# A change to a kernel

A Trainium2 kernel in raw Bass. Each change is traced through the code before it is run; then its result is given, and at the end why.

## The inputs

From the reference program:

~~~python
kernel_name = 'mk_gnn_preln_d1_gnn_r32_d2c505'
_drawn_inputs = setup_inputs
def setup_inputs(seed: int=0):
    np.random.seed(seed)
    _w = jnp.asarray
    def _rec_inputs():
        import jax
        import jax.numpy as jnp
        _gk = jax.random.key(seed)
        x = -0.0003713 + 1 * jax.random.normal(jax.random.fold_in(_gk, 1), (50000, 128), jnp.float32)
        src = jax.random.randint(jax.random.fold_in(_gk, 2), (25000,), 0, 50000, jnp.int32)
        dst = jnp.minimum((50000 * jax.random.uniform(jax.random.fold_in(_gk, 3), (25000,)) ** 2.0).astype(jnp.int32), 49999)
        _o = jnp.argsort(dst, stable=True)
        src = src[_o]
        dst = dst[_o]
        edge_attr_128 = 5.93493e-05 + 1.00006 * jax.random.normal(jax.random.fold_in(_gk, 11), (25000, 128), jnp.float32)
        return (x, src, dst, edge_attr_128)
    x, src, dst, edge_attr_128 = _rec_inputs()
    def _L0_gnn_setup():
        import jax, jax.numpy as jnp
        import numpy as np
        N_NODES = 3125
        N_EDGES = 18750
        D = 128
        H = 256
        LN_EPS = 1e-05
        key = jax.random.key(seed)
        ks = jax.random.split(key, 8)
        x = jax.random.normal(ks[0], (N_NODES, D), dtype=jnp.float32)
        edge_index = jax.random.randint(ks[1], (2, N_EDGES), 0, N_NODES, dtype=jnp.int64)
        edge_attr = jax.random.normal(ks[2], (N_EDGES, D), dtype=jnp.float32)
        s1 = 1.0 / np.sqrt(H)
        s2 = 1.0 / np.sqrt(H)
        W1 = jax.random.uniform(ks[3], (H, H), jnp.float32, -s1, s1)
        b1 = jax.random.uniform(ks[4], (H,), jnp.float32, -s1, s1)
        W2 = jax.random.uniform(ks[5], (H, D), jnp.float32, -s2, s2)
        b2 = jax.random.uniform(ks[6], (D,), jnp.float32, -s2, s2)
        ln_gamma = jnp.ones((D,), jnp.float32)
        ln_beta = jnp.zeros((D,), jnp.float32)
        return {'x': x, 'edge_index': edge_index, 'edge_attr': edge_attr, 'W1': W1, 'b1': b1, 'W2': W2, 'b2': b2, 'ln_gamma': ln_gamma, 'ln_beta': ln_beta}
    _L0_gnn_all = _L0_gnn_setup()
    _L0_gnn_in = {k: v for k, v in _L0_gnn_all.items() if k in ('W1', 'b1', 'W2', 'b2', 'ln_gamma', 'ln_beta')}
    del _L0_gnn_all
    return {'x': x, 'src': src, 'dst': dst, 'edge_attr_128': edge_attr_128, 'L0_gnn_W1': _L0_gnn_in['W1'], 'L0_gnn_b1': _L0_gnn_in['b1'], 'L0_gnn_W2': _L0_gnn_in['W2'], 'L0_gnn_b2': _L0_gnn_in['b2'], 'L0_gnn_ln_gamma': _L0_gnn_in['ln_gamma'], 'L0_gnn_ln_beta': _L0_gnn_in['ln_beta']}
def setup_inputs(seed=0):
    import zlib
    import numpy as np
    out = dict(_drawn_inputs(seed))
    spreads = {'L0_gnn_ln_gamma': (1.0, 0.2), 'L0_gnn_ln_beta': (0.0, 0.1)}
    factors = {}
    for name, (base, spread) in spreads.items():
        noise = np.random.default_rng([zlib.crc32(name.encode()), seed]).standard_normal(out[name].shape)
        drawn = base * np.exp(spread * noise) if base else spread * noise
        out[name] = jnp.asarray(drawn.astype(out[name].dtype))
    for name, factor in factors.items():
        out[name] = (out[name] * factor).astype(out[name].dtype)
    return out
~~~

## The kernel

This version passes the check below. Parts that the changes do not touch are left out, as marked.

~~~python
from contextlib import ExitStack
import concourse.bass as bass
from concourse import mybir
F32 = mybir.dt.float32
F32R = mybir.dt.float32r
F16 = mybir.dt.float16
BF16 = mybir.dt.bfloat16
I32 = mybir.dt.int32
U32 = mybir.dt.uint32
ALU = mybir.AluOpType
ACT = mybir.ActivationFunctionType
AX = mybir.AxisListType
P = 128
TILES = 8
HALF = TILES // 2
BLOCK = P * TILES
RING = 3
X_RING = 6
X_AHEAD = 4
EPS = 1e-5
STREAMS = 4
PAIRS = 2
CAP = P // PAIRS
BIG = 128.0
BATCH = 7
UNROLL = 4 * BATCH
LAG_TABLE = 2 * BATCH
DVE_RANKS = (2, 9, 16)
LAG_DVE_RANK = 4
TURN_BLOCKS = 6
RSQRT_SEED = 0x5F3759DF
NEWTON = 3
OUTSIDE = 1 << 20
class Turn:
    def __init__(self, engine, i):
        self.engine, self.i, self.known = engine, i, {}
    def times(self, factor):
        if factor not in self.known:
            self.known[factor] = self.engine.snap(self.i * factor)
        return self.known[factor]
class Item:
    def __init__(self, n, stride=0, turn=None):
        self.n, self.stride, self.turn = n, stride, turn
    def plus(self, d):
        return Item(self.n + d, self.stride, self.turn)
    def ring(self, size):
        assert self.stride % size == 0
        return self.n % size
    def number(self, factor=1, more=0):
        fixed = factor * self.n + more
        return self.turn.times(factor * self.stride) + fixed if self.turn else fixed
    def group(self, size, factor=1, more=0):
        assert self.stride % size == 0
        fixed = factor * (self.n // size) + more
        return self.turn.times(factor * self.stride // size) + fixed if self.turn else fixed
    def exists(self, count):
        return self.turn is not None or 0 <= self.n < count
    def is_number(self, n):
        return self.turn is None and self.n == n
class Block(Item):
    @property
    def j(self):
        return self.ring(RING)
    @property
    def xj(self):
        return self.ring(X_RING)
    def x_lap(self, factor, more=0):
        return self.group(X_RING, factor, more)
    def plus(self, d):
        return Block(self.n + d, self.stride, self.turn)
    def lap(self, factor, more=0):
        return self.group(RING, factor, more)
    def half(self, c, factor=1, more=0):
        return self.number(2 * factor, factor * c + more)
def at_least(engine, semaphore, value, apart=None):
    if isinstance(value, int):
        if value > 0:
            engine.wait_ge(semaphore, value)
    else:
        engine.wait_ge(semaphore, value)
        if apart is not None:
            engine.sem_inc(apart)
def gnn_layer(nc, x, src, edge_attr, W1, b1, W2, b2, gamma, beta, out):
    nodes, D = x.shape
    edges = edge_attr.shape[0]
    H = W1.shape[1]
    assert D == P and H == 2 * P and nodes % TILES == 0
    NB = -(-nodes // BLOCK)
    LAST_ROWS = (nodes - (NB - 1) * BLOCK) // TILES
    NT = NB * TILES
    EC = -(-edges // P)
    FULL = edges // EC
    REST = edges - FULL * EC
    TURNS = EC // UNROLL
    FIRST_BLOCKS = 3
    assert all((place + LAG_DVE_RANK) % BATCH == BATCH - 1 for place in DVE_RANKS)
    assert EC % UNROLL == 0 and UNROLL % STREAMS == 0 and NT <= 512
    HEAD = 2
    LOOP_TURNS = (NB - 1 - HEAD - X_AHEAD) // TURN_BLOCKS
    TAIL = HEAD + LOOP_TURNS * TURN_BLOCKS
    GROUP = max(n for n in range(1, 129) if edges % n == 0)
    with ExitStack() as ctx:
        def sb(name, shape, dt):
            return ctx.enter_context(nc.sbuf_tensor(name, shape, dt))
        def psum(name, shape, dt=F32):
            return ctx.enter_context(nc.psum_tensor(name, shape, dt))
        def sem(name):
            return ctx.enter_context(nc.semaphore(name))
        spill = nc.dram_tensor("spill", (NB * BLOCK, D), F32, kind="Internal").ap()
# ... lines 110 to 112 left out
        before = sb("before", [P, P], F16)
# ... lines 114 to 160 left out
        w2sum = sb("w2sum", [P, 2], F32)
        b1c = sb("b1c", [P, 2], F32)
        b2f = sb("b2f", [P, D], F32)
        b2c = sb("b2c", [P, D], F32)
        b2sum = sb("b2sum", [P, 1], F32)
        b2p = [sb(f"b2p{i}", [P, D], BF16) for i in range(3)]
        b2r = [sb(f"b2r{i}", [P, D], F32) for i in range(2)]
        b2rows = sb("b2rows", [P, HALF, D], BF16)
        gammas = sb("gammas", [P, D], F32)
        betas = sb("betas", [P, D], F32)
        X = [sb(f"X{j}", [P, TILES, D], F32) for j in range(X_RING)]
        H0 = [sb(f"H0{j}", [P, TILES, D], F32) for j in range(RING)]
        R = [sb(f"R{j}", [P, TILES, D], F32) for j in range(RING)]
        G = [sb(f"G{j}", [P, TILES, D], F32) for j in range(RING)]
        HOT = [sb(f"HOT{j}", [P, TILES, P], F32) for j in range(RING)]
        gather_rows = [sb(f"gather_rows{j}", [P, TILES], U32) for j in range(RING)]
        hi = [sb(f"hi{c}", [P, 2, HALF * P], F32R) for c in range(2)]
        lo = [sb(f"lo{c}", [P, 2, HALF * P], F32R) for c in range(2)]
        S = [sb(f"S{c}", [P, 2, HALF * P], F32) for c in range(2)]
        T = [sb(f"T{c}", [P, HALF, D], F32) for c in range(2)]
        stats = [sb(f"stat{i}", [P, TILES, 6], F32) for i in range(2)]
        msum = sb("msum", [P, TILES], F32)
# ... lines 183 to 188 left out
        guess_off = sb("guess_off", [P, 2 * TILES], F32)
        rstd = [sb(f"rstd{j}", [P, 2 * TILES], F32) for j in range(RING)]
        shift = [sb(f"shift{j}", [P, TILES], F32) for j in range(RING)]
        meansq = [sb(f"meansq{j}", [P, TILES], F32) for j in range(RING)]
        junk_sq = sb("junk_sq", [P, 2, TILES, D], BF16)
        za = psum("za", [P, 2, HALF * P])
# ... lines 195 to 197 left out
        counts = [pre[0][:], pre[1][:], za[:, 0, :], za[:, 1, :]]
        src_loaded, weights_loaded = sem("src_loaded"), sem("weights_loaded")
        src_filled, slots_iota, late_const = sem("src_filled"), sem("slots_iota"), sem("late_const")
        pool_const, dve_const = sem("pool_const"), sem("dve_const")
        dve_step = sem("dve_step")
        w1h_ready, row_sums_ready, weights_ready = sem("w1h_ready"), sem("row_sums_ready"), sem("weights_ready")
        tile_hot, slot_step, slot_hot = sem("tile_hot"), sem("slot_step"), sem("slot_hot")
        counted, ranked, slot_free = sem("counted"), sem("ranked"), sem("slot_free")
        ranked_dve, totals_done, excess_known = sem("ranked_dve"), sem("totals_done"), sem("excess_known")
        counts_done, counts_copied = sem("counts_done"), sem("counts_copied")
        words_copied, words_placed = [sem(f"words_copied{i}") for i in range(PAIRS)], sem("words_placed")
        spill_known, slots_ready = sem("spill_known"), sem("slots_ready")
        pool_step = sem("pool_step")
        spill_zeroed, spill_added = sem("spill_zeroed"), sem("spill_added")
        rows_named = sem("rows_named")
        x_loaded = [sem(f"x_loaded{j}") for j in range(X_RING)]
        stored = [sem(f"stored{j}") for j in range(RING)]
        gathered = [[sem(f"gathered{j}{c}") for c in range(2)] for j in range(RING)]
        bn_done, small, powers_done = sem("bn_done"), sem("small"), sem("powers_done")
        h0_done, turn_done, hot_done, agg_done = sem("h0_done"), sem("turn_done"), sem("hot_done"), sem("agg_done")
        hi_done, lo_done = sem("hi_done"), sem("lo_done")
        pre_done, silu_done, y_done = sem("pre_done"), sem("silu_done"), sem("y_done")
        squares_done = sem("squares_done")
        xb_done, r_done, t_done, out_done = sem("xb_done"), sem("r_done"), sem("t_done"), sem("out_done")
        sp_passed, pool_passed = sem("sp_passed"), sem("pool_passed")
        def run_blocks(engine, step):
            for n in range(HEAD):
                step(Block(n))
            with engine.Fori(0, LOOP_TURNS) as i:
                turn = Turn(engine, i)
                for n in range(HEAD, HEAD + TURN_BLOCKS):
                    step(Block(n, TURN_BLOCKS, turn))
            for n in range(TAIL, NB):
                step(Block(n))
        def run_columns(engine, step, lag):
            for n in range(UNROLL):
                step(Item(n))
            with engine.Fori(0, TURNS - 1) as i:
                turn = Turn(engine, i)
                for n in range(UNROLL, 2 * UNROLL):
                    step(Item(n, UNROLL, turn))
            for n in range(EC, EC + lag):
                step(Item(n))
        def earlier(column, places, more=0):
            before_it = sum(place < column.ring(UNROLL) for place in places)
            return column.group(UNROLL, len(places), before_it + more)
        ACT_RANKS = [place for place in range(UNROLL) if place not in DVE_RANKS]
        block = ctx.enter_context(nc.Block())
        @block.sync
        def _(sp):
            sp.wait_ge(src_filled, 1)
            sp.dma_start(srci[0:FULL, :], src[0:FULL * EC].rearrange("(p c) -> p c", c=EC)).then_inc(src_loaded, 16)
            sp.dma_start(srci[FULL:FULL + 1, 0:REST],
                         src[FULL * EC:edges].rearrange("(p c) -> p c", p=1)).then_inc(src_loaded, 16)
            sp.dma_start(w1f[:], W1.rearrange("(k p) h -> p k h", p=P)).then_inc(weights_loaded, 16)
            sp.dma_start(w2f[:], W2.rearrange("(k p) d -> p k d", p=P)).then_inc(weights_loaded, 16)
            sp.dma_start(b1c[:], b1.rearrange("(k p) -> p k", p=P),
                         allow_slow_non_contiguous=True).then_inc(weights_loaded, 16)
            sp.dma_start(gammas[:], gamma.partition_broadcast(P)).then_inc(weights_loaded, 16)
            sp.dma_start(betas[:], beta.partition_broadcast(P)).then_inc(weights_loaded, 16)
            sp.dma_start(b2f[:], b2.partition_broadcast(P)).then_inc(weights_loaded, 16)
            def load(b):
                at_least(sp, h0_done, b.half(0, 1, 2 - 2 * X_RING), apart=sp_passed)
                at_least(sp, xb_done, b.half(0, 1, 2 - 2 * X_RING), apart=sp_passed)
                rows = LAST_ROWS if b.is_number(NB - 1) else P
                sp.dma_start(X[b.xj][0:rows], x[bass.ds(b.number(BLOCK), rows * TILES), :]
                             .rearrange("(p t) d -> p t d", t=TILES)).then_inc(x_loaded[b.xj], 16)
            def store(b):
                at_least(sp, out_done, b.half(0, 1, 2), apart=sp_passed)
                rows = LAST_ROWS if b.is_number(NB - 1) else P
                sp.dma_start(out[bass.ds(b.number(BLOCK), rows * TILES), :]
                             .rearrange("(p t) d -> p t d", t=TILES), R[b.j][0:rows]).then_inc(stored[b.j], 16)
            for n in range(X_AHEAD):
                load(Block(n))
            def step(b):
                if b.plus(X_AHEAD).exists(NB):
                    load(b.plus(X_AHEAD))
                if not b.is_number(0):
                    store(b.plus(-1))
            run_blocks(sp, step)
            last = Block(NB - 1)
            to = out[(NB - 1) * BLOCK:nodes, :].rearrange("(p t) d -> p t d", t=TILES)
            for c in range(2):
                s = slice(c * HALF, (c + 1) * HALF)
                sp.wait_ge(out_done, last.half(c, 1, 1))
                sp.dma_start(to[:, s, :], R[last.j][0:LAST_ROWS, s, :]).then_inc(stored[last.j], 16)
            for j in range(RING):
                sp.wait_ge(stored[j], 16 * (len(range(j, NB, RING)) + (j == last.j)))
        @block.gpsimd
        def _(pool):
            nc.gpsimd.memset(srci[:], OUTSIDE).then_inc(src_filled, 1)
            nc.gpsimd.memset(ident[:], 0.0).then_inc(pool_step, 1)
            nc.gpsimd.memset(before[:], 1.0).then_inc(pool_step, 1)
            pool.wait_ge(pool_step, 2)
            nc.gpsimd.affine_select(out=ident[:], in_=ident[:], compare_op=ALU.not_equal, fill=1.0, base=0,
                                    pattern=[[-1, P]], channel_multiplier=1).then_inc(pool_step, 1)
            nc.gpsimd.affine_select(out=before[:], in_=before[:], compare_op=ALU.is_gt, fill=0.0, base=0,
                                    pattern=[[1, P]], channel_multiplier=-1).then_inc(pool_step, 1)
            pool.wait_ge(pool_step, 4)
            nc.gpsimd.affine_select(out=before[:], in_=before[:], compare_op=ALU.not_equal, fill=BIG, base=0,
                                    pattern=[[-1, P]], channel_multiplier=1).then_inc(pool_step, 1)
# ... lines 299 to 316 left out
            steps = [5]
            def link(instruction):
                steps[0] += 1
                instruction.then_inc(pool_step, 1)
                pool.wait_ge(pool_step, steps[0])
            pool.wait_ge(weights_loaded, 16 * 6)
            pool.wait_ge(row_sums_ready, 1)
            nc.gpsimd.tensor_scalar(out=b2r[0][:], in0=b2f[:], scalar1=float(D), scalar2=b2sum[:],
                                    op0=ALU.mult, op1=ALU.subtract)
# ... lines 326 to 336 left out
            for i in range(3):
                row = slice(32 * i, 32 * i + 1)
                for t in range(HALF):
                    done = nc.gpsimd.tensor_copy(b2rows[row, t, :], b2p[i][row, :])
            link(done)
            pool.wait_ge(w1h_ready, 1)
            nc.gpsimd.tensor_tensor(out=w1l[:], in0=w1f[:], in1=w1h[:].bitcast(F32),
                                    op=ALU.subtract).then_inc(weights_ready, 1)
            pool.wait_ge(spill_known, 1)
            flag = pool.value_load(spilled_i[0:1, 0:1], min_val=0, max_val=1)
            with pool.If(flag != 0):
                pool.wait_ge(late_const, 1)
                rows_zeroed = P * TILES
                with pool.Fori(0, NB) as n:
                    pool.dma_start(spill[bass.ds(n * rows_zeroed, rows_zeroed), :]
                                   .rearrange("(p t) d -> p t d", t=TILES), G[0][:]).then_inc(spill_zeroed, 16)
                pool.wait_ge(spill_zeroed, 16 * NB)
                with pool.Fori(0, edges // GROUP) as g:
                    first = pool.snap(g * GROUP)
                    with pool.Fori(0, GROUP) as i:
                        node = pool.value_load(src[bass.ds(first + i, 1)].rearrange("(a b) -> a b", a=1),
                                               min_val=0, max_val=nodes - 1)
                        pool.dma_start(spill[bass.ds(node, 1), :], edge_attr[bass.ds(first + i, 1), :],
                                       accum_op=ALU.add).then_inc(spill_added, 16)
                        at_least(pool, spill_added, i * 16 + 16, apart=pool_passed)
                    pool.dma_reset(range(spill_added.num, spill_added.num + 1))
                    pool.sem_clear(spill_added)
            def gather(b, c):
                at_least(pool, rows_named, b.number(1, 1), apart=pool_passed)
                def rows_from(source, last):
                    for t in range(c * HALF, (c + 1) * HALF):
                        nc.gpsimd.indirect_dma_start(
                            G[b.j][:, t, :], None, source,
                            bass.IndirectOffsetOnAxis(ap=gather_rows[b.j][:, t:t + 1], axis=0),
                            bounds_check=last, oob_is_err=False).then_inc(gathered[b.j][c], 16)
                with pool.If(flag != 0):
                    rows_from(spill, NB * BLOCK - 1)
                with pool.If(flag == 0):
                    rows_from(edge_attr, edges - 1)
            pool.wait_ge(late_const, 1)
            for n in range(2):
                for c in range(2):
                    gather(Block(n), c)
            def step(b):
                if b.plus(2).exists(NB):
                    for c in range(2):
                        gather(b.plus(2), c)
            run_blocks(pool, step)
        @block.scalar
        def _(act):
            act.wait_ge(dve_const, 1)
            nc.scalar.activation(warm[:], neg_big[:], ACT.Silu)
            def rank_of(column):
                if column.is_number(2 * BATCH - 1):
                    act.wait_ge(weights_loaded, 16 * 6)
                    nc.scalar.copy(w1h[:], w1f[:]).then_inc(w1h_ready, 1)
                if column.ring(UNROLL) in DVE_RANKS:
                    return
                s = column.ring(STREAMS)
                act.wait_ge(counted, column.number(1, 1))
                nc.scalar.activation(junk_rank[:, s, :], counts[s][:, 0:NT], ACT.Relu, bias=neg_big[:],
                                     accum_out=rank[:, bass.ds(column.number(), 1)]).then_inc(ranked, 1)
            run_columns(act, rank_of, 0)
            act.wait_ge(counts_done, 1)
# ... lines 401 to 408 left out
            def normalise(b, c):
                act.wait_ge(powers_done, b.number(1, 1))
                at_least(act, turn_done, b.half(c, 1, 1 - 2 * RING))
                at_least(act, r_done, b.half(c, 1, 1 - 2 * RING))
                for t in range(c * HALF, (c + 1) * HALF):
                    done = nc.scalar.activation(H0[b.j][:, t, :], X[b.xj][:, t, :], ACT.Relu,
                                                bias=shift[b.j][:, t:t + 1], scale=rstd[b.j][:, t:t + 1])
                done.then_inc(h0_done, 1)
            def split_high(b, c):
                act.wait_ge(turn_done, b.half(c, 1, 1))
                at_least(act, pre_done, b.half(c, 2, -2))
                nc.scalar.copy(hi[c][:, 0, :], za[:, 0, :])
                act.wait_ge(agg_done, b.half(c, 1, 1))
                nc.scalar.copy(hi[c][:, 1, :], za[:, 1, :]).then_inc(hi_done, 1)
            def silu(b, c):
                for m in range(2):
                    act.wait_ge(pre_done, b.half(c, 2, m + 1))
                    at_least(act, y_done, b.half(c, 1, -1))
                    nc.scalar.activation(S[c][:, m, :], pre[m][:], ACT.Silu, bias=b1c[:, m:m + 1]).then_inc(silu_done, 1)
            def squares(b, c):
                p = b.ring(2)
                act.wait_ge(y_done, b.half(c, 1, 1))
                for t in range(HALF):
                    done = nc.scalar.activation(junk_sq[:, p, c * HALF + t, :], y[2 * p + c][:, t * D:(t + 1) * D], ACT.Square,
                                                scale=float(D) ** -0.5,
                                                accum_out=meansq[b.j][:, c * HALF + t:c * HALF + t + 1])
                done.then_inc(squares_done, 1)
# ... lines 436 to 438 left out
            def step(b):
                for c in range(2):
                    silu(b, c)
                    ahead = b.plus(1) if c else b
                    if ahead.exists(NB):
                        split_high(ahead, 1 - c)
                    if b.is_number(0) and c == 0:
                        normalise(b.plus(1), 0)
                    if b.plus(1 + c).exists(NB):
                        normalise(b.plus(1 + c), 1 - c)
                    squares(b, c)
            run_blocks(act, step)
        @block.tensor
        def _(pe):
# ... lines 453 to 459 left out
            def column_step(column):
# ... lines 461 to 470 left out
                if column.exists(EC):
                    pe.wait_ge(tile_hot, column.number(1, 1))
                    nc.tensor.matmul(counts[column.ring(STREAMS)][:, 0:NT], before[:],
                                     hot_tile[:, column.ring(UNROLL), :], **add).then_inc(counted, 1)
                if late.exists(EC):
                    pe.wait_ge(slot_hot, late.group(BATCH, 1, 1))
                    nc.tensor.matmul(table[late.ring(PAIRS)][:, 0:NT],
                                     hot_slot[:, late.ring(UNROLL)].rearrange("p w r -> p (w r)"),
                                     hot_tile[:, late.ring(UNROLL), :], **add).then_inc(slot_free, 1)
            run_columns(pe, column_step, LAG_TABLE)
            for i in range(PAIRS):
# ... lines 482 to 490 left out
            def turn_h(b, c):
                pe.wait_ge(h0_done, b.half(c, 1, 1))
                at_least(pe, hi_done, b.half(c))
                at_least(pe, lo_done, b.half(c))
                for t in range(HALF):
                    done = nc.tensor.transpose(za[:, 0, t * P:(t + 1) * P], H0[b.j][:, c * HALF + t, :], ident[:])
                done.then_inc(turn_done, 1)
            def sum_edges(b, c):
                pe.wait_ge(gathered[b.j][c], b.lap(16 * HALF, 16 * HALF))
                pe.wait_ge(hot_done, b.half(c, 1, 1))
                for t in range(HALF):
                    done = nc.tensor.matmul(za[:, 1, t * P:(t + 1) * P], G[b.j][:, c * HALF + t, :],
                                            HOT[b.j][:, c * HALF + t, :], start=True, stop=True)
                done.then_inc(agg_done, 1)
# ... lines 505 to 517 left out
            def layer2(b, c):
                place = y[2 * b.ring(2) + c]
                if b.is_number(1):
                    pe.wait_ge(slots_ready, 2)
                at_least(pe, t_done, b.half(c, 1, -3))
                nc.tensor.matmul(place[:], ones16[:], b2rows[:].rearrange("p t d -> p (t d)"), start=True, stop=False)
                pe.wait_ge(silu_done, b.half(c, 2, 2))
                for t in range(HALF):
                    for m in range(2):
                        done = nc.tensor.matmul(place[:, t * D:(t + 1) * D], S[c][:, m, t * P:(t + 1) * P],
                                                w2c[:, m, :], start=False, stop=(t == HALF - 1 and m == 1))
                done.then_inc(y_done, 1)
# ... lines 530 to 533 left out
            def step(b):
                for c in range(2):
                    layer1(b, c)
                    ahead = b.plus(1) if c else b
                    if ahead.exists(NB):
                        turn_h(ahead, 1 - c)
                        sum_edges(ahead, 1 - c)
                    layer2(b, c)
            run_blocks(pe, step)
        @block.vector
        def _(dve):
            steps = [0]
            def link(instruction):
                steps[0] += 1
                instruction.then_inc(dve_step, 1)
                dve.wait_ge(dve_step, steps[0])
# ... lines 550 to 557 left out
            nc.vector.tensor_scalar(out=others[:], in0=before[:], scalar1=-1.0, scalar2=1.0,
                                    op0=ALU.mult, op1=ALU.add).then_inc(dve_const, 1)
            dve.wait_ge(src_loaded, 32)
            def bits(dst, a, s1, o1, s2, o2):
                return nc.vector.tensor_scalar(out=dst[:], in0=a[:], scalar1=s1, scalar2=s2, op0=o1, op1=o2)
            shr, shl, band = ALU.logical_shift_right, ALU.logical_shift_left, ALU.bitwise_and
            bits(tmp_a, srci, 10, shr, 3, shl)
            link(bits(tmp_b, srci, TILES - 1, band, None, ALU.bypass))
            link(nc.vector.tensor_tensor(out=tile_of[:], in0=tmp_a[:], in1=tmp_b[:], op=ALU.add))
            bits(tmp_a, srci, 3, shr, P - 1, band)
            link(bits(tmp_b, edge_no, 15, band, 7, shl))
            nc.vector.tensor_tensor(out=word[:, :, 1], in0=tmp_a[:], in1=tmp_b[:], op=ALU.add)
            link(bits(tmp_c, edge_no, 4, shr, None, ALU.bypass))
            link(nc.vector.tensor_scalar(out=word[:, :, 0], in0=tmp_c[:], scalar1=1.0, scalar2=None, op0=ALU.add))
            def statistics(b, t):
                if t == 0:
                    dve.wait_ge(x_loaded[b.xj], b.x_lap(16, 16))
                    at_least(dve, powers_done, b.number(1, -1))
                done = nc.vector.bn_stats(stats[b.ring(2)][:, t, :], X[b.xj][:, t, :])
                if t == TILES - 1:
                    done.then_inc(bn_done, 1)
            SMALLS = 4 + 3 * NEWTON
            def powers(b):
                count = [0]
                def link_small(instruction):
                    count[0] += 1
                    instruction.then_inc(small, 1)
                    place = count[0] - 1
                    if place == 0 and b.exists(NB) and not b.is_number(0):
                        name_rows(b)
                        one_hots(b, 0)
                    if 1 <= place <= TILES and b.plus(1).exists(NB):
                        statistics(b.plus(1), place - 1)
                    if b.plus(-1).exists(NB) and not b.is_number(1):
                        if place in (TILES + 1, TILES + 2):
                            x_plus_beta(b.plus(-1), place - TILES - 1)
                        if place == TILES + 3:
                            residual(b.plus(-1), 0)
                    dve.wait_ge(small, b.number(SMALLS, count[0]))
                stat = stats[b.ring(2)]
                at_least(dve, powers_done, b.number())
                if b.exists(NB):
                    dve.wait_ge(bn_done, b.number(1, 1))
                    nc.vector.tensor_tensor(out=msum[:], in0=stat[:, :, 1], in1=stat[:, :, 4], op=ALU.add)
                    nc.vector.scalar_tensor_tensor(out=m2[:], in0=stat[:, :, 2], scalar=EPS * D, in1=stat[:, :, 5],
                                                   op0=ALU.add, op1=ALU.add)
                link_small(nc.vector.tensor_tensor(out=mdif[:], in0=stat[:, :, 1], in1=stat[:, :, 4],
                                                   op=ALU.subtract))
                link_small(nc.vector.scalar_tensor_tensor(out=mdd[:], in0=mdif[:], scalar=0.25, in1=mdif[:],
                                                          op0=ALU.mult, op1=ALU.mult))
                at_least(dve, squares_done, b.half(0, 1, 2 - 2 * RING))
                nc.vector.tensor_scalar(out=var[:, TILES:], in0=meansq[b.j][:], scalar1=EPS, scalar2=None, op0=ALU.add)
                link_small(nc.vector.scalar_tensor_tensor(out=var[:, 0:TILES], in0=m2[:], scalar=1.0 / D, in1=mdd[:],
                                                          op0=ALU.mult, op1=ALU.add))
                link_small(nc.vector.tensor_scalar(out=guess[0][:].bitcast(I32), in0=var[:].bitcast(I32), scalar1=-0.5,
                                                   scalar2=float(RSQRT_SEED), op0=ALU.mult, op1=ALU.add))
                for i in range(NEWTON):
                    now = guess[i % 2]
                    then = rstd[b.j] if i == NEWTON - 1 else guess[(i + 1) % 2]
                    link_small(nc.vector.scalar_tensor_tensor(out=guess_sq[:], in0=now[:], scalar=-0.5, in1=now[:],
                                                              op0=ALU.mult, op1=ALU.mult))
                    link_small(nc.vector.tensor_tensor(out=guess_off[:], in0=guess_sq[:], in1=var[:], op=ALU.mult))
                    link_small(nc.vector.scalar_tensor_tensor(out=then[:], in0=guess_off[:], scalar=1.5, in1=now[:],
                                                              op0=ALU.add, op1=ALU.mult))
                nc.vector.scalar_tensor_tensor(out=shift[b.j][:], in0=msum[:], scalar=-0.5, in1=rstd[b.j][:, 0:TILES],
                                               op0=ALU.mult, op1=ALU.mult).then_inc(powers_done, 1)
            def rank_of(column):
                at_least(dve, ranked_dve, earlier(column, DVE_RANKS))
                dve.wait_ge(counted, column.number(1, 1))
                nc.vector.scalar_tensor_tensor(
                    out=junk_rank_dve[:], in0=counts[column.ring(STREAMS)][:, 0:NT], scalar=-BIG, in1=zeros_rank[:],
                    op0=ALU.add, op1=ALU.max,
                    accum_out=rank[:, bass.ds(column.number(), 1)]).then_inc(ranked_dve, 1)
            def column_step(column):
                if column.exists(EC):
                    dve.wait_ge(slot_free, column.number(1, 1))
                    nc.vector.tensor_scalar(out=hot_tile[:, column.ring(UNROLL), :], in0=iota_tile[:],
                                            scalar1=tile_of[:, bass.ds(column.number(), 1)], scalar2=None,
# ... lines 636 to 659 left out
                if column.is_number(2 * BATCH - 1):
                    dve.wait_ge(weights_loaded, 16 * 6)
                    nc.vector.tensor_reduce(out=b2sum[:], in_=b2f[:], axis=AX.X, op=ALU.add)
                    nc.vector.tensor_reduce(out=w2sum[:], in_=w2f[:], axis=AX.X,
                                            op=ALU.add).then_inc(row_sums_ready, 1)
                if column.is_number(EC):
                    for t in range(TILES):
# ... lines 667 to 669 left out
            for s in range(PAIRS):
                nc.vector.tensor_tensor(out=total[:, s, :], in0=counts[s][:, 0:NT], in1=counts_last[:, s, :],
                                        op=ALU.add).then_inc(totals_done, 1)
            dve.wait_ge(slot_free, EC + UNROLL)
            nc.vector.tensor_copy(words[:, 0, :], table[0][:, 0:NT]).then_inc(words_copied[0], 1)
# ... lines 675 to 682 left out
            def slot_tables(lo, hi):
# ... lines 684 to 687 left out
                nc.vector.tensor_scalar(out=empty[:, at], in0=slot_word[0][:, at], scalar1=0.0,
                                        scalar2=float(1 << 17), op0=ALU.is_equal, op1=ALU.mult)
                link(nc.vector.tensor_scalar(out=edge16[:, at], in0=slot_word[0][:, at], scalar1=-1.0, scalar2=16.0,
                                             op0=ALU.add, op1=ALU.mult))
                nc.vector.tensor_scalar(out=w2hi[:, at], in0=w2i[:, at], scalar1=7, scalar2=None, op0=shr,
                                        op1=ALU.bypass)
                link(nc.vector.tensor_scalar(out=w2lo[:, at], in0=w2i[:, at], scalar1=P - 1, scalar2=None, op0=band,
                                             op1=ALU.bypass))
                nc.vector.tensor_tensor(out=edge_f[:, at], in0=edge16[:, at], in1=w2hi[:, at], op=ALU.add)
                link(nc.vector.tensor_tensor(out=slot_node[:, at], in0=empty[:, at], in1=w2lo[:, at], op=ALU.add))
                link(nc.vector.tensor_tensor(out=edge_f[:, at], in0=edge_f[:, at], in1=empty[:, at], op=ALU.add))
                nc.vector.tensor_scalar(out=slot_node[:, at], in0=slot_node[:, at], scalar1=kept[:],
                                        scalar2=own_slot[:], op0=ALU.mult, op1=ALU.add)
                nc.vector.scalar_tensor_tensor(out=slot_edge[:, at], in0=edge_f[:, at], scalar=kept[:],
                                               in1=own_part[:, at], op0=ALU.mult, op1=ALU.add).then_inc(slots_ready, 1)
            dve.wait_ge(words_placed, 2)
            slot_tables(0, FIRST_BLOCKS * TILES)
            def name_rows(b):
                if b.is_number(FIRST_BLOCKS):
                    dve.wait_ge(slots_ready, 2)
                at_least(dve, agg_done, b.half(0, 1, 2 - 2 * RING))
                nc.vector.tensor_copy(gather_rows[b.j][:],
                                      slot_edge[:, bass.ds(b.number(TILES), TILES)]).then_inc(rows_named, 1)
            def x_plus_beta(b, c):
                dve.wait_ge(x_loaded[b.xj], b.x_lap(16, 16))
                at_least(dve, stored[b.j], b.lap(16))
                s = slice(c * HALF, (c + 1) * HALF)
                nc.vector.tensor_tensor(out=R[b.j][:, s, :], in0=X[b.xj][:, s, :],
                                        in1=betas[:].unsqueeze(1).to_broadcast([P, HALF, D]),
                                        op=ALU.add).then_inc(xb_done, 1)
            def one_hots(b, c):
                at_least(dve, agg_done, b.half(0, 1, 2 - 2 * RING))
                nc.vector.tensor_tensor(
                    out=HOT[b.j][:, c * HALF:(c + 1) * HALF, :],
                    in0=iota_node[:].unsqueeze(1).to_broadcast([P, HALF, P]),
                    in1=slot_node[:, bass.ds(b.number(TILES, c * HALF), HALF)].unsqueeze(2).to_broadcast([P, HALF, P]),
                    op=ALU.is_equal).then_inc(hot_done, 1)
            def split_low(b, c):
                dve.wait_ge(hi_done, b.half(c, 1, 1))
                at_least(dve, pre_done, b.half(c, 2, -2))
                nc.vector.tensor_tensor(out=lo[c][:], in0=za[:], in1=hi[c][:].bitcast(F32),
                                        op=ALU.subtract).then_inc(lo_done, 1)
            def residual(b, c):
                dve.wait_ge(xb_done, b.half(c, 1, 1))
                dve.wait_ge(h0_done, b.half(c, 1, 1))
                s = slice(c * HALF, (c + 1) * HALF)
                nc.vector.tensor_tensor(out=R[b.j][:, s, :], in0=H0[b.j][:, s, :], in1=R[b.j][:, s, :],
                                        op=ALU.add).then_inc(r_done, 1)
            def scale(b, c):
                dve.wait_ge(powers_done, b.number(1, 1 + RING))
                at_least(dve, out_done, b.half(c, 1, -1))
                for t in range(HALF):
                    n = TILES + c * HALF + t
                    done = nc.vector.scalar_tensor_tensor(
                        out=T[c][:, t, :], in0=y[2 * b.ring(2) + c][:, t * D:(t + 1) * D],
                        scalar=rstd[b.j][:, n:n + 1], in1=gammas[:], op0=ALU.mult, op1=ALU.mult)
                done.then_inc(t_done, 1)
            def result(b, c):
                dve.wait_ge(t_done, b.half(c, 1, 1))
                dve.wait_ge(r_done, b.half(c, 1, 1))
                s = slice(c * HALF, (c + 1) * HALF)
                nc.vector.tensor_tensor(out=R[b.j][:, s, :], in0=T[c][:], in1=R[b.j][:, s, :],
                                        op=ALU.add).then_inc(out_done, 1)
            dve.wait_ge(slots_ready, 1)
            name_rows(Block(0))
            one_hots(Block(0), 0)
            powers(Block(0))
            one_hots(Block(0), 1)
            split_low(Block(0), 0)
            powers(Block(1))
            one_hots(Block(1), 1)
            for c in range(2):
                x_plus_beta(Block(0), c)
            for c in range(2):
                residual(Block(0), c)
            def step(b):
                split_low(b, 1)
                powers(b.plus(2))
                if b.plus(1).exists(NB):
                    split_low(b.plus(1), 0)
                if b.is_number(0):
                    slot_tables(FIRST_BLOCKS * TILES, NT)
                else:
                    for c in range(2):
                        scale(b.plus(-1), c)
                    for c in range(2):
                        result(b.plus(-1), c)
                if b.plus(2).exists(NB):
                    one_hots(b.plus(2), 1)
                if b.plus(1).exists(NB):
                    residual(b.plus(1), 1)
            run_blocks(dve, step)
            powers(Block(NB + 2))
            for c in range(2):
                scale(Block(NB - 1), c)
                result(Block(NB - 1), c)
_INS = ['x', 'src', 'edge_attr_128', 'L0_gnn_W1', 'L0_gnn_b1', 'L0_gnn_W2', 'L0_gnn_b2', 'L0_gnn_ln_gamma',
        'L0_gnn_ln_beta']
def kernel(**inputs):
# ... lines 787 to 792 left out
    for name in _INS:
        a = _np.ascontiguousarray(inputs[name])
        arrays[f"in_{name}_dram"] = a
        args.append(nc.dram_tensor(f"in_{name}_dram", a.shape, _mybir.dt.from_np(a.dtype), kind="ExternalInput").ap())
    shape = _np.asarray(inputs['x']).shape
    args.append(nc.dram_tensor("out_dram", shape, _mybir.dt.float32, kind="ExternalOutput").ap())
# ... lines 799 to 802 left out
~~~

## The check

Each version is built for the chip and then run in the instruction-level simulator with its race detector on. The run must end, and the outputs must be finite and agree with the reference within bounds. A version can fail by a data race, a semaphore race, a deadlock, NaN or inf, wrong values, a read of memory that it has not written, or a refusal by the build. The simulator fills memory that was never written with NaN and refuses most reads of bytes that still belong to an earlier tile. The race detector takes semaphore waits and drains, with what follows from them, as order. Queue order serves between TensorE's matmuls and transposes, except in the row-tile case below; on another engine it does not order a compute instruction's write after an earlier compute instruction's read, whatever the distance. It also counts as data races, when nothing orders them, two engines on one PSUM bank and 32-partition quadrant, reads included; two matmuls from different row tiles of one tiling mode into one bank and quadrant; and two Pool instructions in which different Q7 cores both read or both write the same 16 partitions, the cores being counted from each operand's start partition. A wait on an engine's compute instruction covers its earlier compute instructions. Most reads of SBUF or PSUM bytes last written under another tensor's name are refused, padding included.

## Change 1, to the kernel above

~~~diff
--- before.py
+++ after.py
@@ -167,7 +167,7 @@
         b2r = [sb(f"b2r{i}", [P, D], F32) for i in range(2)]
         b2rows = sb("b2rows", [P, HALF, D], BF16)
         gammas = sb("gammas", [P, D], F32)
-        betas = sb("betas", [P, D], F32)
+        betas = sb("betas", [P, TILES, D], F32)
         X = [sb(f"X{j}", [P, TILES, D], F32) for j in range(X_RING)]
         H0 = [sb(f"H0{j}", [P, TILES, D], F32) for j in range(RING)]
         R = [sb(f"R{j}", [P, TILES, D], F32) for j in range(RING)]
@@ -211,6 +211,9 @@
         spill_zeroed, spill_added = sem("spill_zeroed"), sem("spill_added")
         rows_named = sem("rows_named")
         x_loaded = [sem(f"x_loaded{j}") for j in range(X_RING)]
+        r_loaded = [sem(f"r_loaded{j}") for j in range(RING)]
+        beta_added = [sem(f"beta_added{j}") for j in range(RING)]
+        betas_spread = sem("betas_spread")
         stored = [sem(f"stored{j}") for j in range(RING)]
         gathered = [[sem(f"gathered{j}{c}") for c in range(2)] for j in range(RING)]
         bn_done, small, powers_done = sem("bn_done"), sem("small"), sem("powers_done")
@@ -218,7 +221,7 @@
         hi_done, lo_done = sem("hi_done"), sem("lo_done")
         pre_done, silu_done, y_done = sem("pre_done"), sem("silu_done"), sem("y_done")
         squares_done = sem("squares_done")
-        xb_done, r_done, t_done, out_done = sem("xb_done"), sem("r_done"), sem("t_done"), sem("out_done")
+        r_done, t_done, out_done = sem("r_done"), sem("t_done"), sem("out_done")
         sp_passed, pool_passed = sem("sp_passed"), sem("pool_passed")
         def run_blocks(engine, step):
             for n in range(HEAD):
@@ -254,11 +257,10 @@
             sp.dma_start(b1c[:], b1.rearrange("(k p) -> p k", p=P),
                          allow_slow_non_contiguous=True).then_inc(weights_loaded, 16)
             sp.dma_start(gammas[:], gamma.partition_broadcast(P)).then_inc(weights_loaded, 16)
-            sp.dma_start(betas[:], beta.partition_broadcast(P)).then_inc(weights_loaded, 16)
+            sp.dma_start(betas[:, 0, :], beta.partition_broadcast(P)).then_inc(weights_loaded, 16)
             sp.dma_start(b2f[:], b2.partition_broadcast(P)).then_inc(weights_loaded, 16)
             def load(b):
                 at_least(sp, h0_done, b.half(0, 1, 2 - 2 * X_RING), apart=sp_passed)
-                at_least(sp, xb_done, b.half(0, 1, 2 - 2 * X_RING), apart=sp_passed)
                 rows = LAST_ROWS if b.is_number(NB - 1) else P
                 sp.dma_start(X[b.xj][0:rows], x[bass.ds(b.number(BLOCK), rows * TILES), :]
                              .rearrange("(p t) d -> p t d", t=TILES)).then_inc(x_loaded[b.xj], 16)
@@ -267,11 +269,20 @@
                 rows = LAST_ROWS if b.is_number(NB - 1) else P
                 sp.dma_start(out[bass.ds(b.number(BLOCK), rows * TILES), :]
                              .rearrange("(p t) d -> p t d", t=TILES), R[b.j][0:rows]).then_inc(stored[b.j], 16)
+            def load_residual(b):
+                at_least(sp, stored[b.j], b.lap(16), apart=sp_passed)
+                rows = LAST_ROWS if b.is_number(NB - 1) else P
+                sp.dma_start(R[b.j][0:rows], x[bass.ds(b.number(BLOCK), rows * TILES), :]
+                             .rearrange("(p t) d -> p t d", t=TILES)).then_inc(r_loaded[b.j], 16)
             for n in range(X_AHEAD):
                 load(Block(n))
+                if n < RING - 1:
+                    load_residual(Block(n))
             def step(b):
                 if b.plus(X_AHEAD).exists(NB):
                     load(b.plus(X_AHEAD))
+                if b.plus(2).exists(NB):
+                    load_residual(b.plus(2))
                 if not b.is_number(0):
                     store(b.plus(-1))
             run_blocks(sp, step)
@@ -361,6 +372,10 @@
                         at_least(pool, spill_added, i * 16 + 16, apart=pool_passed)
                     pool.dma_reset(range(spill_added.num, spill_added.num + 1))
                     pool.sem_clear(spill_added)
+            link(nc.gpsimd.tensor_copy(betas[:, 1:TILES, :], betas[:, 0:1, :].to_broadcast([P, TILES - 1, D])))
+            def add_beta(b):
+                at_least(pool, r_loaded[b.j], b.lap(16, 16), apart=pool_passed)
+                pool.dma_start(R[b.j][:], betas[:], accum_op=ALU.add).then_inc(beta_added[b.j], 16)
             def gather(b, c):
                 at_least(pool, rows_named, b.number(1, 1), apart=pool_passed)
                 def rows_from(source, last):
@@ -377,10 +392,16 @@
             for n in range(2):
                 for c in range(2):
                     gather(Block(n), c)
+                if n == 0:
+                    add_beta(Block(0))
             def step(b):
                 if b.plus(2).exists(NB):
                     for c in range(2):
                         gather(b.plus(2), c)
+                        if c == 0:
+                            add_beta(b.plus(1))
+                elif b.plus(1).exists(NB):
+                    add_beta(b.plus(1))
             run_blocks(pool, step)
         @block.scalar
         def _(act):
@@ -588,11 +609,8 @@
                         one_hots(b, 0)
                     if 1 <= place <= TILES and b.plus(1).exists(NB):
                         statistics(b.plus(1), place - 1)
-                    if b.plus(-1).exists(NB) and not b.is_number(1):
-                        if place in (TILES + 1, TILES + 2):
-                            x_plus_beta(b.plus(-1), place - TILES - 1)
-                        if place == TILES + 3:
-                            residual(b.plus(-1), 0)
+                    if place == TILES + 1 and b.plus(-1).exists(NB) and not b.is_number(1):
+                        residual(b.plus(-1), 0)
                     dve.wait_ge(small, b.number(SMALLS, count[0]))
                 stat = stats[b.ring(2)]
                 at_least(dve, powers_done, b.number())
@@ -708,13 +726,6 @@
                 at_least(dve, agg_done, b.half(0, 1, 2 - 2 * RING))
                 nc.vector.tensor_copy(gather_rows[b.j][:],
                                       slot_edge[:, bass.ds(b.number(TILES), TILES)]).then_inc(rows_named, 1)
-            def x_plus_beta(b, c):
-                dve.wait_ge(x_loaded[b.xj], b.x_lap(16, 16))
-                at_least(dve, stored[b.j], b.lap(16))
-                s = slice(c * HALF, (c + 1) * HALF)
-                nc.vector.tensor_tensor(out=R[b.j][:, s, :], in0=X[b.xj][:, s, :],
-                                        in1=betas[:].unsqueeze(1).to_broadcast([P, HALF, D]),
-                                        op=ALU.add).then_inc(xb_done, 1)
             def one_hots(b, c):
                 at_least(dve, agg_done, b.half(0, 1, 2 - 2 * RING))
                 nc.vector.tensor_tensor(
@@ -728,7 +739,7 @@
                 nc.vector.tensor_tensor(out=lo[c][:], in0=za[:], in1=hi[c][:].bitcast(F32),
                                         op=ALU.subtract).then_inc(lo_done, 1)
             def residual(b, c):
-                dve.wait_ge(xb_done, b.half(c, 1, 1))
+                dve.wait_ge(beta_added[b.j], b.lap(16, 16))
                 dve.wait_ge(h0_done, b.half(c, 1, 1))
                 s = slice(c * HALF, (c + 1) * HALF)
                 nc.vector.tensor_tensor(out=R[b.j][:, s, :], in0=H0[b.j][:, s, :], in1=R[b.j][:, s, :],
@@ -756,8 +767,6 @@
             split_low(Block(0), 0)
             powers(Block(1))
             one_hots(Block(1), 1)
-            for c in range(2):
-                x_plus_beta(Block(0), c)
             for c in range(2):
                 residual(Block(0), c)
             def step(b):
~~~

### Trace

1. The diff, hunk by hunk.
 - `betas` grows from `[P, D]` to `[P, TILES, D]`, 512 to 4096 bytes per partition.
 - New semaphores: `r_loaded[0..2]`, `beta_added[0..2]`, `betas_spread`. `xb_done` goes.
 - The beta DMA now fills only `betas[:, 0, :]`.
 - `load` loses its wait on `xb_done`.
 - SP gains `load_residual(b)`: a wait on `stored[b.j]`, then x into `R[b.j]`, incrementing `r_loaded[b.j]`. It is called for blocks 0 and 1 in the prologue and for `b.plus(2)` in each step, between `load` and `store`.
 - Pool gains a copy spreading `betas` over tiles 1..7, and `add_beta(b)`: an accumulating DMA of `betas` onto `R[b.j]`, incrementing `beta_added[b.j]`. It is called in the prologue for block 0 and in each step for `b.plus(1)`.
 - Vector loses `x_plus_beta`. `residual(b, 0)` moves to place `TILES + 1`, and `residual` waits on `beta_added`.

2. Sizes. nodes = 50000, so NB = 49 and `LAST_ROWS` = (50000 - 49152) / 8 = 106. `HEAD` = 2, `LOOP_TURNS` = (49 - 1 - 2 - 4) // 6 = 7, `TAIL` = 44. Blocks 0 and 1 are therefore static steps with plain integer numbers. Blocks 2 to 43 run in the loop, and 44 to 48 are static again. The space total cannot be formed, since many tensor declarations are left out. Six net semaphores are added, against the 256 on the core, of which some are reserved, and the printed list is below that.

3. The spread copy on Pool. Is slot 0 written before it is read? `pool.wait_ge(weights_loaded, 16 * 6)` stands earlier on Pool, and all six weight DMAs still increment that semaphore, so all of slot 0 has landed. Input and output are SBUF fp32 on the same partitions, so each Q7 core stays in its own 16. `link` then waits for `pool_step`, so the later accumulating DMAs read finished bytes. The unused `betas_spread` does no harm. This place closes.

4. Legality of the accumulating DMA. `pool.dma_start(R[b.j][:], betas[:], accum_op=ALU.add)` is issued from Pool with fp32 on both sides. The Trainium skill ties accumulation during DMA to SWDGE, which this is. Its warning is that an accumulate must not sit beside another access to the same bytes. The load is ordered ahead of it by `at_least(pool, r_loaded[b.j], b.lap(16, 16), ...)`: for block 0 that is 16, the full count. Vector's later access waits on `beta_added[b.j]` at `b.lap(16, 16)`. For the first lap, the order load, accumulate, residual is closed by full counts.

5. The last block. `load_residual(Block(48))` writes 106 partitions, while `add_beta` touches 128. Partitions 106 to 127 of `R[0]` would hold block 45's finished values, which are written and finite, and `store` leaves them out. No unwritten read follows there.

6. The removed `xb_done` wait in `load`. Was it guarding another reader of `X`? Its reader was `x_plus_beta`, which is gone. The remaining printed readers are `normalise`, covered by `h0_done`, and `statistics`. The latter precedes `powers_done`, on which `normalise` waits, so `h0_done` covers it too. This closes.

7. SP's `load_residual` by hand. The wait is `at_least(sp, stored[b.j], b.lap(16), apart=sp_passed)`, and `lap(16)` is 16 * (n // 3).
 - Prologue: load(0), load_residual(0) with value 0, so no wait is emitted; load(1), load_residual(1) likewise; load(2); load(3).
 - step(0): load(4), whose `h0_done` value is 8 + 2 - 12 = -2, so no wait. load_residual(2): n // 3 = 0, no wait. No store, as `b.is_number(0)`.
 - step(1): load(5), whose `h0_done` value is 10 + 2 - 12 = 0, so no wait. load_residual(3): j = 0, n // 3 = 1, value 16. This emits `wait_ge(stored[0], 16)`. Only after it comes `store(b.plus(-1))`, that is store(0).

8. Who can bring `stored[0]` to 16? The increments are `.then_inc(stored[b.j], 16)` in `store` and `.then_inc(stored[last.j], 16)` for the last block, both on SP. Blocks with j = 0 are 0, 3, 6 and so on, and the first is store(0). It stands behind the wait in SP's own stream. Nothing printed on another engine increments `stored`; Vector only read it, and that reading has been removed. The left-out lines belong to other engines' setup, not to SP's code, which is fully printed.
 The wait executes on the issuing sequencer before later instructions of that stream, so store(0) is never issued. The Trainium skill says that semaphore waits of DMAs happen on the issuing sequencer before dispatch.

9. Could the offset be misread? load_residual is for b + 2 and the ring is 3, so the buffer's previous owner is b + 2 - 3 = b - 1, exactly the block stored later in the same step. A middle trip, b = 20: load_residual(22) needs 16 * 7 on `stored[1]`, so blocks 1, 4, ..., 19 must be stored, and store(19) follows it. The same inversion holds in every step from b = 1. In the old code the store did not wait on itself: Vector held the `stored` wait while SP was free to issue.

10. Can a race be met sooner? Up to the stall the new DMAs are load_residual(0..2) into three distinct `R` buffers, and add_beta(0..2) behind their loads. `residual` and `result` on these blocks follow `beta_added`. No new unordered access is found there. Pool eventually waits on `r_loaded[0]` at 32 in add_beta(3), which never comes, and Vector stalls at `beta_added[0]` in residual(3, 0), if not before.

11. Weighing. The accumulate ordering, the spread copy and the last block's extra partitions close. The self-wait on SP in step(1) is certain on every schedule, because it rests on one engine's program order and on a semaphore with a single incrementing engine. The forecast is a hang: SP waits for ever at `stored[0] >= 16` before store(0).

Verdict before the run: it deadlocks (chance of passing: 2 in 100).

### Result

The version deadlocked.

~~~text
DeadlockException: Deadlock detected!
simulate(): machine quiescent with 21 timeline(s) still parked — deadlock:
  Core 0: SP waits for an instruction of its own.
  The program has branches, so an instruction said to be still to come may never run.
  Core 0: SP is stuck at I-71 (DMACopy, kernel.py:275): stored0 (Sem144) is 0 and must be >= 16. SP I-73 (DMACopy, kernel.py:270) would add 16, but comes 1 instruction after this wait, on the same engine; 5 more instructions would add to it.
  Core 0: PE is stuck at I-3077 (Matmult, 
~~~

## Trying a fix

Steps 7 and 8 found it: SP's I-71, `load_residual(Block(3))`, needs `stored0` at 16 while it is 0, and I-73 on SP, `store(Block(0))`, stands behind it. The PE line is cut. The repair must issue `store(b.plus(-1))` before the load that reuses its buffer.

~~~diff
--- before.py
+++ after.py
@@ -282,8 +282,8 @@
                 if b.plus(X_AHEAD).exists(NB):
                     load(b.plus(X_AHEAD))
+                if not b.is_number(0):
+                    store(b.plus(-1))
                 if b.plus(2).exists(NB):
                     load_residual(b.plus(2))
-                if not b.is_number(0):
-                    store(b.plus(-1))
             run_blocks(sp, step)
             last = Block(NB - 1)
~~~

Block b + 2 now waits for a store already issued. That store needs `result(b.plus(-1), c)`, which needs no residual load later than block b + 1, so no cycle remains. Each reload follows a full `stored` count, and each accumulate a full `r_loaded` count. No space or semaphore is added. The risk is a fault behind the hang in the looped waits or the accumulating DMA, which ran for three blocks at most. Chance of passing: 86 in 100.

The patched version passed the check.

The pass confirms that issuing `store(b.plus(-1))` first cures the fault, with the change's loads and accumulating DMAs kept; the patched version was not run on a chip. It adds no more order than the reuse of `R` needs, since that store's data must be out before the refill. SP still waits for the store to complete before it issues the next step's `load`, an overlap that the original had.

## Why change 1 failed

The rule is in the Trainium skill's page on DMA: a DMA's semaphore wait happens on the issuing sequencer before dispatch, so nothing behind it in that stream can satisfy it. In the original kernel the wait on `stored[b.j]` stood in `x_plus_beta` on Vector, which left SP free to issue the store. A chip would hang too, by that rule; not run.

The trace in hindsight. The forecast of the trace was right, and steps 7 and 8 decided it.

Step 9 has one false statement: "The same inversion holds in every step from b = 1". `load_residual` is guarded by `b.plus(2).exists(NB)`, and NB = 49, so it holds for b = 1 to 46; steps 47 and 48 issue no residual load. Step 8 is also too broad in saying that the left-out lines belong to other engines' setup: lines 110 to 112 and 114 to 160, for example, lie among the shared declarations. SP's code is fully printed all the same.

Step 3's `pool_step` count crosses left-out lines. The patched version keeps the spread copy, the accumulating DMA over 128 partitions and the shorter wait in `load` unchanged, so its pass agrees with what steps 3 to 6 conclude for the simulator, though no run tested any of them alone.

To carry over. When a buffer's refill moves onto the queue that also drains it, find which block's drain the refill waits for and check that it is issued earlier on that queue. Here a ring of 3 with a lookahead of 2 demanded the store issued just after the wait.
